# A change to a kernel

A Trainium2 kernel in raw Bass. Each change is traced through the code before it is run; then its result is given, and at the end why.

## The inputs

The reference program's inputs, by name, type and shape:

~~~text
L0_attn_x: float32 [2, 1024, 128]
L0_attn_w_down_q: float32 [64, 128]
L0_attn_w_down_kv: float32 [64, 128]
L0_attn_w_up_q: float32 [1024, 64]
L0_attn_w_up_k: float32 [1024, 64]
L0_attn_w_up_v: float32 [1024, 64]
L0_attn_w_out: float32 [128, 1024]
L0_attn_ln_scale: float32 [128]
L0_attn_ln_bias: float32 [128]
L0_ffn_gate_w: float32 [128, 8]
L0_ffn_gate_b: float32 [8]
L0_ffn_w1: float32 [8, 128, 512]
L0_ffn_b1: float32 [8, 512]
L0_ffn_w2: float32 [8, 512, 128]
L0_ffn_b2: float32 [8, 128]
L0_c: float32 [2, 128]
L0_wmod: float32 [128, 768]
~~~

## The kernel

This version passes the check below. Parts that the changes do not touch are left out, as marked.

~~~python
from contextlib import ExitStack
import numpy as np
import concourse.bass as bass
from concourse import mybir
ALU = mybir.AluOpType
ACT = mybir.ActivationFunctionType
AX = mybir.AxisListType
F32 = mybir.dt.float32
F32R = mybir.dt.float32r
I32 = mybir.dt.int32
P = 128
B, S, D = 2, 1024, 128
# ... lines 13 to 15 left out
HP = H // 2
NPAIR = B * HP
HALF = 512
NSTEP = 2 * TB
NGRP = NSTEP // 2
NMAX = 2 * TB
# ... lines 22 to 39 left out
def build(nc, t, out):
    ctx = ExitStack()
    with ctx:
# ... lines 43 to 70 left out
        at = [0]
        def part(size):
# ... lines 73 to 77 left out
        tmp = part(HALF)
# ... lines 79 to 88 left out
        hi_of, lo_of = (q_hi, k_hi), (q_lo, k_lo)
        one_row = sb("one_row", [P, P], F32R)
        neg_row = sb("neg_row", [P, 2, S], F32R)
        probs = sb("probs", [P, 4, 2, HALF])
# ... lines 93 to 111 left out
        g_tmp, g_abs = [probs[:, 2 + n, 0, :].rearrange("p (b m d) -> p b m d", b=B, m=2) for n in range(2)]
# ... lines 113 to 149 left out
        ps_s = pb("ps_s", (P, 4, HALF))
        ps_m = pb("ps_m", (P, 2, HALF))
        ps_o = pb("ps_o")
        ps_x = pb("ps_x")
        signals = {
            "cond_exp": "exp(-c) is there (scalar)",
            "cond_wide": "silu(c) as equal columns (vector)",
            "mod_product": "a part of the modulations is in PSUM (tensor)",
            "mod_copied": "and in SBUF (scalar)",
            "mod_scales": "1 is added to the scales (vector)",
            "gates": "the gates are kept away from zero (vector)",
            "residual": "a batch's x has its gated first block input (gpsimd)",
            "g_product": "half of the folded output weights is in PSUM (tensor)",
            "g_copied": "and in SBUF (scalar)",
            "g_gated": "one batch's, times its gate (gpsimd)",
            "var_ready": "variances of a batch's tokens, before the attention (vector)",
            "dev_ready": "their roots (scalar)",
            "inv_ready": "the inverse roots of batch 1's and its shifts (vector)",
            "norm0": "batch 0's x is normalised (vector)",
            "norm1": "batch 1's x is normalised (scalar)",
            "modulated": "a step of batch 1's modulation (gpsimd)",
            "tile_norm": "a tile's second normalisation, batch 0 (vector)",
            "tile_norm_1": "the same for batch 1 (scalar)",
            "features_T": "four tiles transposed (tensor)",
            "features": "and scaled and biased in SBUF (scalar)",
            "latent_product": "a part of the latents (tensor)",
            "latent_hi": "its upper bits (scalar)",
            "latent_lo": "its lower bits (batch 0: vector, batch 1: gpsimd)",
            "latent_copied": "batch 1: the whole of it is in SBUF (scalar)",
            "value_product": "a batch's latents with tokens on partitions (tensor)",
            "values": "and in SBUF (scalar)",
            "constants": "vector's constants",
            "tables": "gpsimd's constants",
            "pool_step": "gpsimd's steps that read each other",
            "vector_step": "vector's steps that read each other",
            "weights_split": "a step of the split of a pair's up projections (gpsimd)",
# ... lines 186 to 194 stand in the diff
            "pool_upper": "pair 1: its upper bits (scalar)",
            "pool_lower": "pair 1: its lower bits (gpsimd)",
            "max_product": "both heads' scores of 128 queries for the maxima (tensor)",
            "max_reduced": "their rows' maxima (vector)",
            "max_row": "both heads' maxima of half the queries, negated (vector)",
            "scores": "both heads' scores of a step, less the maximum (tensor)",
            "probs": "their probabilities (scalar)",
            "sums": "values times a step's probabilities, both heads (tensor)",
            "added": "a step is in the sums of probabilities (gpsimd)",
            "den_product": "a pair's denominators; half of the last pair's (tensor)",
            "den_read": "and read (scalar)",
            "den_columns": "half of the last pair's, queries on partitions (tensor)",
            "inverses": "denominators inverted (vector)",
            "sums_copied": "latent sums of half a pair are in SBUF (scalar)",
            "divided": "and divided (vector)",
            "out_product": "half a pair's share of the output (tensor)",
            "out_added": "and added to x (vector)",
            "var2_ready": "variances of batch 0's sums, then of batch 1's by halves (vector)",
            "inv2_step": "a step of batch 0's inverse roots (gpsimd)",
            "inv2_ready": "the inverse roots, batch 0's with their shifts (gpsimd)",
# ... lines 215 to 217 left out
            "norm2_T": "half of it transposed (tensor)",
            "norm2_features": "and in SBUF (scalar)",
            "logit_product": "a batch's logits (tensor)",
            "logits": "biased, less their maximum (vector)",
            "logit_exp": "their exponentials (scalar)",
            "counts": "running counts of the experts' tokens (vector)",
            "counts_before": "summed over partitions (tensor)",
            "weighted": "a batch's tokens times their score (vector)",
            "slots": "first a batch's slots, then its tiles' experts (vector)",
            "slots_T": "a tile of slots transposed (tensor)",
            "slots_in": "and in SBUF (scalar)",
            "hidden_product": "a tile's hidden layer (tensor)",
            "hidden": "with bias and relu (scalar)",
            "y_product": "a tile's outputs (tensor)",
            "y_copied": "and in SBUF (scalar, from tile T_DVE on vector with b2)",
            "finished": "times the gate, plus the tokens' x (vector)",
            "token_ids": "the tokens of a group's slots (vector)",
# ... lines 235 to 250 left out
        LAST = NPAIR - 1
        def n_step(p, st):
            return NSTEP * p + st + 1
# ... lines 254 to 266 left out
        def n_unit(q, u):
            return 4 * (q == 1) + u + 1 if q < 2 else 4 * (q - 1) + u + 1
        def n_up(q, u):
            return n_unit(q, u) + (4 if q >= 2 else 0)
        def uppers(q, n):
            return (s["pool_upper"], n - 4) if q == 1 else (s["upper"], n)
        def lowers(q):
            return (s["pool_lower"], 4) if q == 1 else (s["lower"], all_units(q))
        def all_units(q):
            return n_unit(q, 3)
# ... lines 277 to 281 left out
        def units_of_max(q, n):
            qt, kh = max_tile(n)
            return n_unit(q, max(UNITS.index((0, qt // 4)), UNITS.index((1, kh))))
# ... lines 285 to 289 left out
        T_BANK = [ps_s[:, 0, :], ps_s[:, 1, :], ps_m[:, 0, :], ps_m[:, 1, :]]
        C_BANK = [ps_s[:, 2, :], ps_s[:, 3, :], ps_s[:, 0, :], ps_s[:, 1, :],
                  ps_m[:, 0, :], ps_m[:, 1, :], ps_o[:], ps_x[:]]
        V_BANK = [ps_m[:, 0, :], ps_m[:, 0, :]]
# ... lines 294 to 299 stand in the diff
        count_bank = [ps_x[:], ps_m[:, 1, :]]
        def max_banks(q, n):
            return ps_s[:, 2 * (n % 2):2 * (n % 2) + 2, :] if q == 0 else ps_m[:]
        @block.tensor
        def _(pe):
            pe.wait_ge(s["cond_wide"], 1)
            pe.wait_ge(wmod_in, 16)
            for b in range(B):
                for n in range(2):
                    nc.tensor.matmul(ps_s[:, 2 * b + n, 0:3 * D], c_rep[:, b, :], wmod_sb[:, n * 3 * D:(n + 1) * 3 * D],
                                     start=True, stop=True).then_inc(s["mod_product"], 1)
            def folded():
                pe.wait_ge(vo_in, 32)
                for n, bank in enumerate((ps_m[:, 1, :], ps_o[:])):
# ... lines 314 to 335 left out
            def up(q, u):
                w, c = unit_columns(q, u)
                if u == 0:
                    pe.wait_ge(s["weights_split"], 2 * (q + 1))
                if q == 0 and u == 0:
                    pe.wait_ge(s["latent_lo"], 4)
                if q == 0 and u == 2:
                    pe.wait_ge(s["values"], 1)
                    pe.wait_ge(s["g_copied"], 2)
                if q == 1:
                    pe.wait_ge(s["lower"], n_unit(0, u))
# ... lines 347 to 353 stand in the diff
                src = (cq, ck)[w][:, b * S + c.start:b * S + c.stop]
                for twin, bank in enumerate(unit_banks(q, u)[0:2 if q < 2 else 1]):
                    for n, m in enumerate((wh, wl)):
                        ins = nc.tensor.matmul(bank, m[:, q % 2, w, twin, :], src, start=(n == 0), stop=(n == 1))
                ins.then_inc(s["up_product"], 1)
            def maxima(q, n):
                qt, kh = max_tile(n)
                pe.wait_ge(*uppers(q, units_of_max(q, n)))
                if q == 0 and n < 2:
                    pe.wait_ge(s["up_copied"], n + 1)
                ge(pe, s["max_reduced"], n - 1 if q == 0 else NMAX * q + n)
                bank = max_banks(q, n)
                for h in range(2):
# ... lines 367 to 373 stand in the diff
                ge(pe, s["probs"], n_step(p, st) - 2)
                if kt == 0:
                    pe.wait_ge(row_placed[half], 128 * (p + 1))
                if p > 0 and st == (5 if p == LAST else 3):
                    pe.wait_ge(s["den_read"], n_den(p - 1))
                if 0 < p < LAST and st in (11, 15):
                    pe.wait_ge(s["out_added"], n_part(p - 1, st == 15))
                if p == LAST and st == 13:
                    pe.wait_ge(s["out_added"], n_part(p - 1, 0))
                kc, qc = slice(kt * P, (kt + 1) * P), slice(half * HALF, (half + 1) * HALF)
# ... lines 384 to 393 stand in the diff
            def pv(p, st):
                half, kt = divmod(st, TB)
                pe.wait_ge(s["probs"], n_step(p, st))
                if kt == 0:
                    ge(pe, s["sums_copied"], 2 * p + half)
                for h in range(2):
                    ins = nc.tensor.matmul(ps_o[64 * h:64 * h + 64, :], c_all[:, (p // HP) * TB + kt, :], probs[:, st % 4, h, :],
                                           start=(kt == 0), stop=(kt == TB - 1))
                ins.then_inc(s["sums"], 1)
            def denominators(p, bank):
                for half in range(2):
                    wait_adds(pe, p, TB * half + TB - 1)
                    for h in range(2):
                        ins = nc.tensor.matmul(bank[quarter(2 * half + h), :], ones[:, 0:32], acc[:, buf(p, half), h, :],
                                               start=True, stop=True)
                ins.then_inc(s["den_product"], 1)
            def den_steps(st):
                half, kt = divmod(st, TB)
                for n in range(2):
                    for h in range(2):
                        ins = nc.tensor.matmul(ps_m[quarter(2 * h + n), half, :], ones[:, 0:32], probs[:, (st + n) % 4, h, :],
                                               start=(kt == 0), stop=(kt == TB - 2))
                if kt == TB - 2:
                    ins.then_inc(s["den_product"], 1)
            def den_columns(half):
                pe.wait_ge(s["den_read"], n_den(LAST, half))
                ge(pe, s["out_added"], n_part(LAST, 0) if half else 0)
                for n in range(4):
                    ins = nc.tensor.matmul(ps_m[:, 0, 2 * n:2 * n + 2], den[:, n * P:(n + 1) * P], head_row[:],
                                           start=True, stop=True)
                ins.then_inc(s["den_columns"], 1)
            def last_outputs(half):
                pe.wait_ge(s["sums_copied"], n_part(LAST, half))
                if half == 0:
                    pe.wait_ge(s["inverses"], n_den(LAST, 0))
                pe.wait_ge(s["out_added"], n_part(LAST, half) - 1)
                for n in range(4):
                    for h in range(2):
                        ins = nc.tensor.matmul(last_banks[half][h][:, n * P:(n + 1) * P],
                                               ou[rows(h), buf(LAST, half), n * P:(n + 1) * P],
                                               g_all[rows(h), LAST // HP, LAST % HP, :], start=True, stop=True)
                ins.then_inc(s["out_product"], 1)
            def outputs(p, half, bank):
                pe.wait_ge(s["divided"], n_part(p, half))
                if p % HP == 0 and half == 0:
                    pe.wait_ge(s["g_gated"], p // HP + 1)
                for n in range(4):
                    ins = nc.tensor.matmul(bank[:, n * P:(n + 1) * P], ou[:, buf(p, half), n * P:(n + 1) * P],
                                           g_all[:, p // HP, p % HP, :], start=True, stop=True)
                ins.then_inc(s["out_product"], 1)
# ... lines 444 to 451 left out
            up(0, 0)
            up(0, 1)
            values(0)
            folded()
            up(0, 2)
            up(0, 3)
            up(1, 0)
            up(1, 1)
            for n in range(NMAX):
                maxima(0, n)
                if n == 1:
                    up(1, 2)
                    up(1, 3)
# ... lines 465 to 475 left out
            def h2_features(b, g):
                pe.wait_ge(s["norm2"], g + 2 if b else 1)
                bank = ps_m[:, g, :] if b else ps_x[:]
                if b == 0:
                    pe.wait_ge(*lowers(LAST))
                    ge(pe, s["norm2_features"], g)
                elif g == 0:
                    pe.wait_ge(s["inverses"], n_den(LAST, 1))
                for n in range(4):
                    ins = nc.tensor.transpose(bank[:, n * P:(n + 1) * P], h2[:, TB * b + 4 * g + n, :], ident[:])
                ins.then_inc(s["norm2_T"], 1)
            def logits(b, halves):
                pe.wait_ge(s["norm2_features"], 2 * b + halves[-1] + 1)
                for n in range(4 * halves[0], 4 * halves[-1] + 4):
                    ins = nc.tensor.matmul(logit_bank[b][:, n * E:(n + 1) * E], h2T[:, n * P:(n + 1) * P], gw_sb[:],
                                           start=True, stop=True)
                if halves[-1]:
                    ins.then_inc(s["logit_product"], 1)
            def counts_before(b):
                pe.wait_ge(s["counts"], b + 1)
# ... lines 496 to 548 stand in the diff
            pv(LAST, NSTEP - 1)
            den_columns(1)
            def slots_T(i, k):
                g = k // GS
                if k == NA * GS:
                    pe.wait_ge(tile_in, 16)
                elif k % GS == 0 or k == NA * GS + 1:
                    pe.wait_ge(group_in[g % NR], 16 * (g // NR + 1))
                ge(pe, s["slots_in"], k)
                nc.tensor.transpose(ps_s[:, 2, 0:P], xs[g % NR][:, k % GS, 0:D], ident[:]).then_inc(s["slots_T"], 1)
            expert = {}
            def up_e(i, k):
# ... lines 561 to 567 left out
                for c in range(4):
                    ins = nc.tensor.matmul(ps_s[:, i % 2, c * P:(c + 1) * P], w1_sb[i][:, c * P:(c + 1) * P], xT[i % 2],
# ... lines 570 to 582 left out
            last_outputs(1)
            for k in range(NG * GS):
                up_e(k % NI, k)
                if k == T_LOG[1]:
                    logits(1, (1,))
# ... lines 588 to 594 left out
                if k in T_FEAT:
                    h2_features(1, T_FEAT.index(k))
                if k == T_LOG[0]:
                    logits(1, (0,))
                if k == T_CN:
                    counts_before(1)
            down_e((NG * GS - 1) % NI, NG * GS - 1)
        @block.scalar
        def _(act):
# ... lines 604 to 610 left out
            for n in range(4):
                act.wait_ge(s["mod_product"], n + 1)
                dst = mod[:, n // 2, 3 * (n % 2):3 * (n % 2) + 3, :].rearrange("p a d -> p (a d)")
                nc.scalar.copy(dst, ps_s[:, n, 0:3 * D]).then_inc(s["mod_copied"], 1)
# ... lines 615 to 623 left out
            def folded_out():
                for n, bank in enumerate((ps_m[:, 1, :], ps_o[:])):
                    act.wait_ge(s["g_product"], n + 1)
                    nc.scalar.copy(g_raw[:, n * HALF:(n + 1) * HALF], bank).then_inc(s["g_copied"], 1)
# ... lines 628 to 633 left out
            def latent_upper(n):
# ... lines 635 to 637 left out
                nc.scalar.copy((cq, ck)[w][:, c:c + HALF], C_BANK[n]).then_inc(s["latent_hi"], 1)
                if n >= 4:
                    nc.scalar.copy(latent_raw[n - 4], C_BANK[n][64:128, :]).then_inc(s["latent_copied"], 1)
            def values_out(b):
                act.wait_ge(s["value_product"], b + 1)
                nc.scalar.copy(c_all[:, TB * b:TB * b + TB, :].rearrange("p a l -> p (a l)"), V_BANK[b]).then_inc(s["values"], 1)
            def upper(q, u):
                w, c = unit_columns(q, u)
# ... lines 646 to 655 stand in the diff
            def expo(p, st):
                act.wait_ge(s["scores"], n_step(p, st))
                n = n_step(p, st) - 4
                if n > 0:
                    act.wait_ge(s["sums"], n)
                    if n <= NSTEP * LAST:
                        wait_adds(act, *divmod(n - 1, NSTEP))
                nc.scalar.activation(probs[:, st % 4, :, :], ps_s[:, 2 * (st % 2):2 * (st % 2) + 2, :], ACT.Exp,
                                     scale=SCALE).then_inc(s["probs"], 1)
            def o_out(p, half):
                act.wait_ge(s["sums"], NSTEP * p + TB * half + TB)
                ge(act, s["out_product"], n_part(p, half) - (2 if half else 4))
                nc.scalar.copy(ou[:, buf(p, half), :], ps_o[:]).then_inc(s["sums_copied"], 1)
            def den_out(p, bank, half=0):
                act.wait_ge(s["den_product"], n_den(p, half))
                ge(act, den_cols_in, 64 * p)
                ge(act, s["den_columns"], half)
                nc.scalar.copy(den[:], bank).then_inc(s["den_read"], 1)
# ... lines 674 to 677 left out
            def up_copy(u):
                act.wait_ge(s["up_product"], n_unit(1, u))
                straight, swapped = unit_banks(1, u)
                nc.scalar.copy(turn_a[u], straight)
                nc.scalar.copy(turn_b[u], swapped).then_inc(s["up_copied"], 1)
            def upper_1(u):
                w, c = unit_columns(1, u)
                act.wait_ge(s["pool_rotated"], u + 1)
                nc.scalar.copy(hi_of[w][:, 1, c], turn_a[u]).then_inc(s["pool_upper"], 1)
# ... lines 687 to 690 left out
            upper(0, 0)
            upper(0, 1)
            up_copy(0)
            upper(0, 2)
            up_copy(1)
            upper(0, 3)
# ... lines 697 to 715 left out
            def h2T_out(b, g):
                act.wait_ge(s["norm2_T"], 2 * b + g + 1)
                to = h2T[:, g * HALF:(g + 1) * HALF]
                if b and g:
                    act.wait_ge(mod_col_in, 32)
                    ins = nc.scalar.activation(to, ps_m[:, g, :], ACT.Identity, bias=mod_col[:, 0:1], scale=mod_col[:, 1:2])
                else:
                    ins = nc.scalar.copy(to, ps_m[:, g, :] if b else ps_x[:])
                ins.then_inc(s["norm2_features"], 1)
# ... lines 725 to 754 stand in the diff
                act.wait_ge(s["hidden_product"], k + 1)
                ge(act, s["y_product"], k - 1)
                for c in range(4):
                    ins = nc.scalar.activation(hid[i % 2][:, c * P:(c + 1) * P], ps_s[:, i % 2, c * P:(c + 1) * P], ACT.Relu,
                                               bias=b1_sb[i][:, c:c + 1])
                ins.then_inc(s["hidden"], 1)
            def slots_out(i, k):
                act.wait_ge(s["slots_T"], k + 1)
                ge(act, s["hidden_product"], k - 1)
                nc.scalar.copy(xT[i % 2], ps_s[:, 2, 0:P]).then_inc(s["slots_in"], 1)
            def y_out(i, k):
                act.wait_ge(s["y_product"], k + 1)
                nc.scalar.copy(ys[k % NY], Y_BANK[k % 3][:, 0:D]).then_inc(s["y_copied"], 1)
            slots_out(0, 0)
            for k in range(NA * GS):
# ... lines 770 to 776 left out
                if k == T_LOG[1]:
                    exp_logits(1)
# ... lines 779 to 784 left out
        def _(pool):
# ... lines 786 to 825 left out
            def residual(b, step):
# ... lines 827 to 830 left out
                else:
                    pool.wait_ge(s["residual"], 2 * b + 1)
                    V.tensor_tensor(x_sb[:, tb, :], x_sb[:, tb, :], h0[:, tb, :], ALU.add).then_inc(s["residual"], 1)
            def modulate(step):
# ... lines 835 to 840 left out
                V.tensor_tensor(hb, hb, wide(1, 1 - step), (ALU.mult, ALU.add)[step]).then_inc(s["modulated"], 1)
# ... lines 842 to 851 left out
            def turn_1(u):
# ... lines 853 to 860 left out
                V.tensor_tensor(a, a, b, ALU.add).then_inc(s["pool_rotated"], 1)
# ... lines 862 to 874 left out
            def add(p, st):
                half, kt = divmod(st, TB)
                pool.wait_ge(s["probs"], n_step(p, st))
                if kt == 1:
                    first = probs[:, (st - 1) % 4, :, :]
                    ge(pool, s["den_product"], n_den(p + half - 2))
                else:
                    first = acc[:, buf(p, half), :, :]
                    pool.wait_ge(s["added"], n_add(p, st) - 1)
                V.tensor_tensor(acc[:, buf(p, half), :, :], first, probs[:, st % 4, :, :], ALU.add).then_inc(s["added"], 1)
# ... lines 885 to 895 left out
            def modulate_2(step):
# ... lines 897 to 901 left out
                V.tensor_tensor(hb, hb, wide(0, 4 - step), (ALU.mult, ALU.add)[step]).then_inc(s[("norm2_scaled", "norm2")[step]], 1)
# ... lines 903 to 913 left out
            for p in range(LAST):
                for st in range(NSTEP):
# ... lines 916 to 923 left out
                    if st == 0 and 1 <= p <= 4:
                        pool.wait_ge(s["added"], n_add(p - 1, NSTEP - 1))
# ... lines 926 to 931 left out
            def place(k):
# ... lines 933 to 945 left out
        def _(dve):
# ... lines 947 to 976 left out
            def normalise(dst, src, tiles):
                for k in tiles:
                    ins = V.tensor_scalar(dst[:, k, :], src[:, k, :], mv[:, k, 0:1], sd[:, 0, k:k + 1],
                                          ALU.subtract, ALU.mult)
                    if dst is hn:
# ... lines 982 to 999 left out
            mod_now = lambda m: ps_s[:, 0:1, m * D:(m + 1) * D].to_broadcast([P, TB, D])
            then(V.scalar_tensor_tensor(out=hb, in0=mod_now(1), scalar=1.0, in1=hb, op0=ALU.add, op1=ALU.mult))
            then(V.tensor_tensor(hb, hb, mod_now(0), ALU.add))
# ... lines 1003 to 1013 left out
            def turn(q, u):
                w, c = unit_columns(q, u)
                straight, swapped = unit_banks(q, u)
                n = n_unit(q, u)
                dve.wait_ge(s["up_product"], n_up(q, u))
                V.tensor_tensor(straight, straight, cos_sb[:, c], ALU.mult).then_inc(s["turned"], 1)
                part = tmp[:, 0:c.stop - c.start]
                ge(dve, s["rotated"], n - 1)
                V.tensor_tensor(part, swapped, sin_sb[:, c], ALU.mult).then_inc(s["turned"], 1)
                dve.wait_ge(s["turned"], 2 * n)
                V.tensor_tensor(straight, straight, part, ALU.add).then_inc(s["rotated"], 1)
            def turn_cos(q, u):
                straight, swapped = unit_banks(q, u)
                dve.wait_ge(s["swapped"], n_swap(q, u))
                V.tensor_tensor(straight, straight, cos_sb[:, unit_columns(q, u)[1]], ALU.mult).then_inc(s["turned"], 1)
            def turn_sin(q, u):
                straight, swapped = unit_banks(q, u)
                V.tensor_tensor(swapped, swapped, sin_sb[:, unit_columns(q, u)[1]], ALU.mult).then_inc(s["turned"], 1)
            def turn_sum(q, u):
# ... lines 1033 to 1043 stand in the diff
                dve.wait_ge(s["max_product"], NMAX * q + n + 1)
                ge(dve, s["max_row"], 2 * q + n // TB - 1)
                V.reduce_max(mx[:, :, kh, qt], max_banks(q, n), AX.X).then_inc(s["max_reduced"], 1)
            def neg_max(q, half):
                dve.wait_ge(s["max_reduced"], NMAX * q + TB * (half + 1))
                ge(dve, row_placed[half], 128 * q)
                V.tensor_reduce(nm[:, half, :, :], mx[:, :, :, 4 * half:4 * half + 4].rearrange("p h k t -> p h t k"),
                                AX.X, ALU.max, negate=True).then_inc(s["max_row"], 1)
# ... lines 1052 to 1060 left out
            V.scalar_tensor_tensor(out=gates, in0=g_tmp, scalar=-1.0, in1=gates,
                                   op0=ALU.add, op1=ALU.mult).then_inc(s["gates"], 1)
            dve.wait_ge(rot_in, 32)
            turn(0, 0)
            for u in range(1, 4):
                turn(0, u)
                lower(0, u - 1)
            lower(0, 3)
            for n in range(8):
                reduce_max(0, n)
# ... lines 1071 to 1075 left out
            neg_max(0, 0)
            for n in range(8, NMAX):
                reduce_max(0, n)
            neg_max(0, 1)
            def recip(p):
                dve.wait_ge(den_cols_in, 64 * p + 64)
                V.reciprocal(rc[:], denc[:]).then_inc(s["inverses"], 1)
            def divide(p, half):
                dve.wait_ge(inv_in, 64 * p + 64)
                dve.wait_ge(s["sums_copied"], 2 * p + half + 1)
                o = ou[:, buf(p, half), :]
                V.tensor_tensor(o, o, rr[:, half, :], ALU.mult).then_inc(s["divided"], 1)
            def out_add(p, half, bank):
                dve.wait_ge(s["out_product"], n_part(p, half))
                if p % HP == 0 and half == 0:
                    dve.wait_ge(s["residual"], 2 * (p // HP) + 2)
                k = (p // HP) * TB + 4 * half
                xt = x_sb[:, k:k + 4, :]
                V.tensor_tensor(xt, xt, bank.rearrange("p (t d) -> p t d", d=D), ALU.add).then_inc(s["out_added"], 1)
            def recip_last(half):
                dve.wait_ge(s["den_columns"], half + 1)
                V.reciprocal(rc_col[:, half, :], ps_m[:, 0, 0:8]).then_inc(s["inverses"], 1)
            def out_add_last(half):
                dve.wait_ge(s["out_product"], n_part(LAST, half))
                dve.wait_ge(s["inverses"], n_den(LAST, half))
                for h in range(2):
                    for n in range(4):
                        xt = x_sb[:, TB + 4 * half + n, :]
                        ins = V.scalar_tensor_tensor(out=xt, in0=last_banks[half][h][:, n * P:(n + 1) * P],
                                                     scalar=rc_col[:, half, 2 * n + h:2 * n + h + 1], in1=xt,
                                                     op0=ALU.mult, op1=ALU.add)
# ... lines 1107 to 1123 left out
            def block_out(half):
# ... lines 1125 to 1137 left out
                V.tensor_tensor(h2[:, ts, :], h2[:, ts, :], wide(3), ALU.add).then_inc(s["norm2"], 1)
                dve.wait_ge(s["norm2"], 2)
            def block_rows():
# ... lines 1141 to 1144 left out
                then(V.tensor_tensor(h2[:, ts, :], h2[:, ts, :], wide(3), ALU.add))
# ... lines 1146 to 1149 left out
            def judge(b):
# ... lines 1151 to 1155 left out
                then(V.tensor_tensor(r[2], by_tok(logit_bank[b][:, 0:TB * E]), row(gb_sb[:]), ALU.add))
                then(V.reduce_max(rs[:, 0, :], r[2], AX.X))
                V.tensor_tensor(r[0], r[2], tok(rs[:, 0, :]), ALU.subtract).then_inc(s["logits"], 1)
            def choose(b):
                r = [by_tok(rt[b][:, n, :]) for n in range(8)]
                dve.wait_ge(s["logits"], b + 1)
                then(V.scalar_tensor_tensor(out=r[4], in0=r[0], scalar=0.0, in1=row(rev[:]), op0=ALU.is_equal, op1=ALU.mult))
                then(V.reduce_max(rs[:, 4, :], r[4], AX.X))
# ... lines 1164 to 1166 left out
                then(V.scalar_tensor_tensor(out=r[6], in0=r[5], scalar=-2.0, in1=r[1], op0=ALU.mult, op1=ALU.add))
                V.reciprocal(rs[:, 2, :], rs[:, 1, :])
                then(V.reduce_max(rs[:, 5, :], r[6], AX.X))
# ... lines 1170 to 1173 left out
                then(V.reduce_max(rs[:, 6, :], r[7], AX.X))
                then(V.tensor_tensor(rs[:, 9, :], rs[:, 6, :], rs[:, 8, :], ALU.add))
                then(V.tensor_tensor(rs[:, 11, :], rs[:, 9, :], rs[:, 4, :], ALU.min))
                one_hot, count = rt[b][:, 8, :], rt[b][:, 9, :]
                then(V.tensor_tensor(by_exp(one_hot), rev[:].unsqueeze(2).to_broadcast([P, E, TB]),
                                     rs[:, 11, :].unsqueeze(1).to_broadcast([P, E, TB]), ALU.is_equal))
                V.tensor_tensor_scan(count, again[:], one_hot, 0.0, ALU.mult, ALU.add).then_inc(s["counts"], 1)
# ... lines 1181 to 1184 left out
                then(V.tensor_tensor(rs[:, 10, :], rs[:, 7, :], rs[:, 5, :], ALU.add))
# ... lines 1186 to 1190 left out
            def find_slots(b):
                one_hot, count, at = rt[b][:, 8, :], rt[b][:, 9, :], rt[b][:, 10, :]
                dve.wait_ge(s["counts_before"], b + 1)
# ... lines 1194 to 1197 left out
                then(V.tensor_tensor_scan(cn[:, 3, :], ones_sq[:, 0:E], cn[:, 2, :], 0.0, ALU.mult, ALU.add))
                then(V.tensor_tensor(cn[:, 4, :], cn[:, 3, :], cn[:, 2, :], ALU.subtract))
                then(V.scalar_tensor_tensor(out=cn[:, 5, :], in0=cn[:, 4, :], scalar=float(P), in1=before,
                                            op0=ALU.mult, op1=ALU.add))
                then(V.tensor_tensor(by_exp(at), by_exp(count), cn[:, 5, :].unsqueeze(2).to_broadcast([P, E, TB]), ALU.add))
                then(V.tensor_tensor(at, at, one_hot, ALU.mult))
                then(V.reduce_sum(rs[:, 0, :], at.rearrange("p (e t) -> p t e", e=E), AX.X))
                V.tensor_scalar_add(slot[:, b * TB:(b + 1) * TB], rs[:, 0, :], -1.0).then_inc(s["slots"], 1)
                scaled(b)
                then(V.tensor_tensor(cmp3[:], cn[:, 3, :].unsqueeze(2).to_broadcast([P, E, NSL]),
                                     tix[:].unsqueeze(1).to_broadcast([P, E, NSL]), ALU.is_le))
# ... lines 1209 to 1247 stand in the diff
            recip(p - 1)
            find_slots(0)
            divide(p - 1, 0)
            divide(p - 1, 1)
            out_add(p - 1, 0, ps_s[:, 3, :])
            out_add(p - 1, 1, ps_x[:])
# ... lines 1254 to 1261 left out
            def y_out(i, k):
# ... lines 1263 to 1265 left out
                V.tensor_tensor(y, Y_BANK[k % 3][:, 0:D], b2_sb[i], ALU.add).then_inc(s["y_copied"], 1)
                finish(k)
            def finish(k):
# ... lines 1269 to 1271 left out
                V.tensor_tensor(y, y, xs[k // GS % NR][:, k % GS, D + PAD:ROW], ALU.add).then_inc(s["finished"], 1)
# ... lines 1273 to 1300 left out
        def _(sp):
# ... lines 1302 to 1304 left out
            def max_rows(q, half):
                sp.wait_ge(s["max_row"], 2 * q + half + 1)
                if q >= 2:
                    sp.wait_ge(s["scores"], n_step(q - 2, TB * half + TB - 1))
# ... lines 1309 to 1360 left out
            max_rows(0, 0)
            max_rows(0, 1)
            weights(3)
            for p in range(NPAIR):
# ... lines 1365 to 1371 stand in the diff
                    den_cols(p - 1, (0, 1))
                    inv_rows(p - 1, (0, 1))
                    inv_spread(p - 1, (0, 1))
                if p < LAST:
# ... lines 1376 to 1420 left out
def layout(i):
    def up(w):
        w = np.asarray(w).reshape(HP, 2, DH // 2, 2, LAT).transpose(0, 4, 1, 3, 2)
        w = np.stack([w, w[:, :, :, ::-1]], 2).reshape(HP, LAT, 2, P)
        return np.concatenate([w, w], 1)
    cos, sin = tables()
    f = lambda a: np.ascontiguousarray(np.asarray(a))
    return {
# ... lines 1429 to 1434 left out
        "wqk": f(np.stack([up(i["L0_attn_w_up_q"]), up(i["L0_attn_w_up_k"])], 2)),
# ... lines 1436 to 1455 left out
~~~

## The check

Each version is built for the chip and then run in the instruction-level simulator with its race detector on. The run must end, and the outputs must be finite and agree with the reference within bounds. A version can fail by a data race, a semaphore race, a deadlock, NaN or inf, wrong values, a read of memory that it has not written, or a refusal by the build. The simulator fills memory that was never written with NaN and refuses most reads of bytes that still belong to an earlier tile. The race detector takes semaphore waits and drains, with what follows from them, as order. Queue order serves between TensorE's matmuls and transposes, except in the row-tile case below; on another engine it does not order a compute instruction's write after an earlier compute instruction's read, whatever the distance. It also counts as data races, when nothing orders them, two engines on one PSUM bank and 32-partition quadrant, reads included; two matmuls from different row tiles of one tiling mode into one bank and quadrant; and two Pool instructions in which different Q7 cores both read or both write the same 16 partitions, the cores being counted from each operand's start partition. A wait on an engine's compute instruction covers its earlier compute instructions. Most reads of SBUF or PSUM bytes last written under another tensor's name are refused, padding included.

## Change 1, to the kernel above

~~~diff
--- before.py
+++ after.py
@@ -186,9 +186,9 @@
             "up_product": "a part of q or k and its swapped twin are in PSUM (tensor)",
             "turned": "a product with cos or sin (vector)",
             "swapped": "its halves of 32 rows changed places, in SBUF (scalar)",
-            "rotated": "their sum: a part of the rotated q or k, in PSUM (vector)",
+            "rotated": "their sum: a part of the rotated q or k, in PSUM (pair 0) or SBUF (vector)",
             "upper": "its upper bits (scalar)",
-            "lower": "its lower bits; its banks are free (vector)",
+            "lower": "its lower bits; its place is free (vector)",
             "up_copied": "pair 1: a part and its twin are in SBUF (scalar)",
             "pool_turned": "pair 1: a product with cos or sin (gpsimd)",
             "pool_rotated": "pair 1: their sum (gpsimd)",
@@ -294,6 +294,8 @@
         U_BANKS = [(ps_s[:, 0, :], ps_s[:, 1, :]), (ps_s[:, 2, :], ps_s[:, 3, :]), (ps_m[:, 0, :], ps_m[:, 1, :]), (ps_o[:], ps_x[:])]
         def unit_banks(q, u):
             return U_BANKS[u] if q < 2 else (ps_x[:], tmp)
+        def turned_at(q, u):
+            return U_BANKS[u][0] if q < 2 else tmp
         last_banks = [(ps_m[:, 0, :], ps_x[:]), (ps_x[:], ps_m[:, 1, :])]
         Y_BANK = [ps_s[:, 3, :], ps_o[:], ps_x[:]]
         logit_bank = [ps_x[:], ps_m[:, 0, :]]
@@ -347,7 +349,7 @@
                 if q == 2 and u == 0:
                     pe.wait_ge(s["latent_copied"], 4)
                 elif q >= 2:
-                    pe.wait_ge(s["lower"], n_unit(q, u) - 1)
+                    pe.wait_ge(s["rotated"], n_unit(q, u) - 1)
                 if q == HP and u == 0:
                     pe.wait_ge(s["latent_lo"], 8)
                 b = q // HP
@@ -367,7 +369,8 @@
                     ins = nc.tensor.matmul(bank[:, h, :], q_hi[rows(h), q % 3, qt * P:(qt + 1) * P],
                                            k_hi[rows(h), q % 3, kh * HALF:(kh + 1) * HALF], start=True, stop=True)
                 ins.then_inc(s["max_product"], 1)
-            def score(p, st):
+            def score(p, st, between=None):
+                at, q, n = between or (0, 0, 0)
                 half, kt = divmod(st, TB)
                 if st == 0:
                     pe.wait_ge(*lowers(p))
@@ -384,10 +387,14 @@
                 bank = [ps_s[:, 2 * (st % 2) + h, :] for h in range(2)]
                 for h in range(2):
                     nc.tensor.matmul(bank[h], k_hi[rows(h), p % 3, kc], q_hi[rows(h), p % 3, qc], start=True, stop=False)
+                if at == 1:
+                    maxima(q, n)
                 for h in range(2):
                     nc.tensor.matmul(bank[h], k_lo[rows(h), p % 3, kc], q_hi[rows(h), p % 3, qc], start=False, stop=False)
                 for h in range(2):
                     nc.tensor.matmul(bank[h], k_hi[rows(h), p % 3, kc], q_lo[rows(h), p % 3, qc], start=False, stop=False)
+                if at == 3:
+                    maxima(q, n)
                 for h in range(2):
                     ins = nc.tensor.matmul(bank[h], one_row[rows(h), :], neg_row[rows(h), p % 2, qc], start=False, stop=True)
                 ins.then_inc(s["scores"], 1)
@@ -496,53 +503,69 @@
                 last_tile = rt[b][:, 9, :].rearrange("p (e t) -> p e t", e=E)[:, :, TB - 1]
                 nc.tensor.matmul(count_bank[b][:, 0:E], tri[:], last_tile, start=True, stop=True)
                 nc.tensor.matmul(count_bank[b][:, E:2 * E], ones_sq[:], last_tile, start=True, stop=True).then_inc(s["counts_before"], 1)
-            for p in range(NPAIR):
-                for g in range(NGRP):
-                    if p < LAST:
-                        maxima(p + 1, 2 * g)
-                    score(p, 2 * g)
-                    score(p, 2 * g + 1)
-                    if p < LAST:
-                        maxima(p + 1, 2 * g + 1)
-                    if p == LAST - 1:
-                        if g in (2, 3):
-                            h2_features(0, g - 2)
-                        if g == 4:
-                            logits(0, (0, 1))
-                    if p == LAST and g == 1:
-                        pe.wait_ge(s["max_reduced"], NMAX * NPAIR)
-                    if p == LAST and g > 0:
-                        pe.wait_ge(s["probs"], n_step(p, 2 * g - 1))
-                        den_steps(2 * g - 2)
-                    if p + 2 <= LAST and g % 2:
-                        up(p + 2, g // 2)
-                    for n in (2 * g - 2, 2 * g - 1):
-                        if n >= 0:
-                            pv(p, n)
-                        elif p > 0:
-                            pv(p - 1, NSTEP + n)
-                    if p == LAST:
-                        if g == 3:
-                            counts_before(0)
-                        if g in (1, 5):
-                            pe.wait_ge(s["probs"], n_step(p, 2 * g + 1))
-                        if g == 1:
-                            denominators(p - 1, ps_s[:, 2, :])
-                        if g == 5:
-                            outputs(p - 1, 0, ps_s[:, 3, :])
-                            outputs(p - 1, 1, ps_x[:])
-                            den_columns(0)
-                        if g == 6:
-                            last_outputs(0)
+            def values_of(p, first, count):
+                for n in range(first, first + count):
+                    if n >= 0:
+                        pv(p, n)
                     elif p > 0:
-                        if g in (0, 4, 6):
-                            pe.wait_ge(s["probs"], n_step(p, 2 * g + 1))
-                        if g == 0:
-                            denominators(p - 1, ps_s[:, 2, :])
-                        if g == 4:
-                            outputs(p - 1, 0, ps_s[:, 3, :])
-                        if g == 6:
-                            outputs(p - 1, 1, ps_s[:, 3, :])
+                        pv(p - 1, NSTEP + n)
+            def odd_group(p, g):
+                if p == 0 or g not in (5, 7):
+                    maxima(p + 1, 2 * g)
+                score(p, 2 * g)
+                score(p, 2 * g + 1, (1, p + 1, 2 * g + 1))
+                if p == LAST - 1 and g == 3:
+                    h2_features(0, 1)
+            def even_group(p, g):
+                if p == 0 and g == 0:
+                    pe.wait_ge(s["max_reduced"], NMAX - 1)
+                score(p, 2 * g, (3, p + 1, 2 * g))
+                score(p, 2 * g + 1)
+                maxima(p + 1, 2 * g + 1)
+                if p == LAST - 1 and g == 2:
+                    h2_features(0, 0)
+                if p == LAST - 1 and g == 4:
+                    logits(0, (0, 1))
+                if p + 2 <= LAST:
+                    up(p + 2, g // 2)
+                values_of(p, 2 * g - 4, 4)
+                if p > 0 and g == 0:
+                    pe.wait_ge(s["probs"], n_step(p, 2 * g + 1))
+                    denominators(p - 1, ps_s[:, 2, :])
+                if p > 0 and g in (4, 6):
+                    maxima(p + 1, 2 * g + 2)
+                    pe.wait_ge(s["probs"], n_step(p, 2 * g + 1))
+                    outputs(p - 1, g // 2 - 2, ps_s[:, 3, :])
+            def last_group(g):
+                p = LAST
+                score(p, 2 * g)
+                score(p, 2 * g + 1)
+                if g == 1:
+                    pe.wait_ge(s["max_reduced"], NMAX * NPAIR)
+                if g > 0:
+                    pe.wait_ge(s["probs"], n_step(p, 2 * g - 1))
+                    den_steps(2 * g - 2)
+                    values_of(p, 2 * g - 2, 2)
+                else:
+                    values_of(p, -4, 4)
+                if g == 3:
+                    counts_before(0)
+                if g in (1, 5):
+                    pe.wait_ge(s["probs"], n_step(p, 2 * g + 1))
+                if g == 1:
+                    denominators(p - 1, ps_s[:, 2, :])
+                if g == 5:
+                    outputs(p - 1, 0, ps_s[:, 3, :])
+                    outputs(p - 1, 1, ps_x[:])
+                    den_columns(0)
+                if g == 6:
+                    last_outputs(0)
+            for p in range(LAST):
+                for g in range(0, NGRP, 2):
+                    even_group(p, g)
+                    odd_group(p, g + 1)
+            for g in range(NGRP):
+                last_group(g)
             pe.wait_ge(s["probs"], NSTEP * NPAIR)
             den_steps(NSTEP - 2)
             pv(LAST, NSTEP - 2)
@@ -646,10 +669,10 @@
                 act.wait_ge(s["rotated"], n_unit(q, u))
                 if q >= 3:
                     act.wait_ge(s["scores"], n_step(q - 3, NSTEP - 1))
-                nc.scalar.copy(hi_of[w][:, q % 3, c], unit_banks(q, u)[0]).then_inc(s["upper"], 1)
+                nc.scalar.copy(hi_of[w][:, q % 3, c], turned_at(q, u)).then_inc(s["upper"], 1)
             def swap(q, u):
                 act.wait_ge(s["up_product"], n_up(q, u))
-                act.wait_ge(s["rotated"], n_unit(q, u) - 1)
+                act.wait_ge(s["lower"], n_unit(q, u) - 1)
                 for j in range(4):
                     ins = nc.scalar.copy(tmp[quarter(j), :], ps_x[quarter(j ^ 1), :])
                 ins.then_inc(s["swapped"], 1)
@@ -725,30 +748,35 @@
             def exp_logits(b):
                 act.wait_ge(s["logits"], b + 1)
                 nc.scalar.activation(rt[b][:, 1, :], rt[b][:, 0, :], ACT.Exp).then_inc(s["logit_exp"], 1)
-            for p in range(NPAIR):
+            for p in range(LAST):
                 for g in range(NGRP):
-                    if p > 0 and g == (2 if p == LAST else 1):
-                        den_out(p - 1, ps_s[:, 2, :])
-                    if g == 5 and p == LAST:
-                        den_out(p, ps_m[:, 0, :])
-                    if g == 1 and 2 <= p + 1 <= LAST:
-                        upper(p + 1, 3)
-                    if g in (3, 5, 7) and p + 2 <= LAST:
-                        upper(p + 2, g // 2 - 1)
+                    if g % 2 == 0 and p + 2 <= LAST:
+                        swap(p + 2, g // 2)
                     expo(p, 2 * g)
                     expo(p, 2 * g + 1)
-                    if g % 2 and p + 2 <= LAST:
-                        swap(p + 2, g // 2)
                     if g == 0 and p > 0:
                         o_out(p - 1, 1)
+                        den_out(p - 1, ps_s[:, 2, :])
                     if g == 4:
                         o_out(p, 0)
+                    if g % 2 == 0 and p + 2 <= LAST:
+                        upper(p + 2, g // 2)
                     if p == HP + 2 and g in (3, 4, 5, 6):
                         h2_rows(range(2 * g - 6, 2 * g - 4))
                     if p == LAST - 1 and g in (2, 3):
                         h2T_out(0, g - 2)
-                    if p == LAST and g == 0:
-                        exp_logits(0)
+            for g in range(NGRP):
+                if g == 2:
+                    den_out(LAST - 1, ps_s[:, 2, :])
+                if g == 5:
+                    den_out(LAST, ps_m[:, 0, :])
+                expo(LAST, 2 * g)
+                expo(LAST, 2 * g + 1)
+                if g == 0:
+                    o_out(LAST - 1, 1)
+                    exp_logits(0)
+                if g == 4:
+                    o_out(LAST, 0)
             den_out(LAST, ps_m[:, 1, :], 1)
             o_out(LAST, 1)
             def hidden(i, k):
@@ -1033,11 +1061,11 @@
                 straight, swapped = unit_banks(q, u)
                 n = n_unit(q, u)
                 dve.wait_ge(s["turned"], 2 * n)
-                V.tensor_tensor(straight, straight, swapped, ALU.add).then_inc(s["rotated"], 1)
+                V.tensor_tensor(turned_at(q, u), straight, swapped, ALU.add).then_inc(s["rotated"], 1)
             def lower(q, u):
                 w, c = unit_columns(q, u)
                 dve.wait_ge(s["upper"], n_unit(q, u))
-                V.tensor_tensor(lo_of[w][:, q % 3, c], unit_banks(q, u)[0], hi_of[w][:, q % 3, c].bitcast(F32),
+                V.tensor_tensor(lo_of[w][:, q % 3, c], turned_at(q, u), hi_of[w][:, q % 3, c].bitcast(F32),
                                 ALU.subtract).then_inc(s["lower"], 1)
             def reduce_max(q, n):
                 qt, kh = max_tile(n)
@@ -1209,39 +1237,34 @@
                 then(V.reduce_sum(tcount[:], cmp3[:].rearrange("p e t -> p t e"), AX.X))
                 V.tensor_scalar(eid[:, b * NSL:(b + 1) * NSL], tcount[:], float(E - 1), None, ALU.min).then_inc(s["slots"], 1)
                 dve.wait_ge(s["slots"], 2 * b + 2)
-            for p in range(NPAIR):
-                for g in range(NGRP):
-                    if g == 5 and 1 <= p < LAST:
-                        out_add(p - 1, 0, ps_s[:, 3, :])
-                    if g == 7 and 1 <= p < LAST:
-                        out_add(p - 1, 1, ps_s[:, 3, :])
-                    if p < LAST:
-                        reduce_max(p + 1, 2 * g)
-                    q, u = (p + 2, g // 2 - 1) if g > 1 else (p + 1, 3)
-                    if 2 <= q <= LAST:
-                        if g % 2:
-                            lower(q, u)
-                        else:
-                            turn_cos(q, u)
-                            turn_sin(q, u)
-                    if p < LAST:
-                        reduce_max(p + 1, 2 * g + 1)
-                        if g % 4 == 3:
-                            neg_max(p + 1, g // 4)
-                    if 2 <= q <= LAST and g % 2 == 0:
-                        turn_sum(q, u)
-                    if 0 < p < LAST:
-                        if g == 1:
-                            recip(p - 1)
-                        if g == 3:
-                            divide(p - 1, 0)
-                        if g == 5:
-                            divide(p - 1, 1)
+            for p in range(LAST):
+                for g in range(0, NGRP, 2):
+                    u = g // 2
+                    reduce_max(p + 1, 2 * g)
+                    if 2 <= p + 1 and g == 0:
+                        lower(p + 1, 3)
+                    if p + 2 <= LAST and g > 0:
+                        lower(p + 2, u - 1)
+                    if p > 0 and g == 2:
+                        recip(p - 1)
+                    reduce_max(p + 1, 2 * g + 1)
+                    if p > 0 and g in (4, 6):
+                        divide(p - 1, u - 2)
+                    if p + 2 <= LAST:
+                        turn_cos(p + 2, u)
+                        turn_sin(p + 2, u)
+                        turn_sum(p + 2, u)
                     if p == HP + 1:
                         if g in (2, 4):
                             block_stats(T0[2 * g - 4:2 * g])
                         if g == 6:
                             block_norm(T0)
+                    reduce_max(p + 1, 2 * g + 2)
+                    if p > 0 and g in (4, 6):
+                        out_add(p - 1, u - 2, ps_s[:, 3, :])
+                    reduce_max(p + 1, 2 * g + 3)
+                    if g in (2, 6):
+                        neg_max(p + 1, g // 4)
             p = LAST
             judge(0)
             choose(0)
@@ -1365,7 +1388,7 @@
                 if p > 0:
                     max_rows(p, 1)
                     if p == LAST:
-                        sp.wait_ge(s["rotated"], all_units(LAST))
+                        sp.wait_ge(s["lower"], all_units(LAST))
                         sp.wait_ge(s["weights_split"], 2 * NPAIR)
                         sp.wait_ge(s["g_gated"], B)
                         expert_weights(0, E)
~~~

### Trace

1. The hunks, in order.
 - Comments: wording of two signals only.
 - `turned_at`: for q >= 2 the rotated part lives in `tmp` (SBUF), not `ps_x`.
 - `up`: the wait moves from `lower` to `rotated`, bank `ps_x`.
 - `score`: `maxima` may run between its matmuls, banks `ps_m` against `ps_s`.
 - Tensor loop: split into even, odd and last groups. `pv` comes in fours, and `up` moves to even groups.
 - Scalar: `upper` reads `tmp`; `swap` waits on `lower`; the order of `swap`, `expo`, `den_out` and `upper` changes.
 - Vector: `turn_sum` writes `tmp`, `lower` reads it, and the loop is reordered.
 - Sync: waits `lower` instead of `rotated` for the last pair.

2. Constants used: `n_step` is 16p+st+1, and g runs 0..7. Sixteen maxima per pair follow from NSTEP = 16.

3. Is `ps_x` free when `up` overwrites it? Its readers for unit n-1 are `swap` (scalar), then `turn_cos`, which waits `swapped`, then `turn_sum`, which increments `rotated`. The wait `rotated >= n_unit(q,u)-1` therefore covers all three. Later readers now use `tmp`. For q=2, u=0 the wait is `latent_copied >= 4`; its fourth increment is the second copy from `C_BANK[7]`, which is `ps_x`. Where `up_copy(3)` sits relative to it is in lines left out.

4. Is `tmp` free when `swap` overwrites it? Unit n-1 is read by `upper` and then `lower`, and `lower` waits `upper >= n_unit`. `swap` waits `lower >= n_unit-1`, so both reads are done. For q=2, u=0 the value is 4, met after `lower(0, 3)`, which follows all `turn(0,u)` uses of `tmp`. The read `turned_at(q,u)` in `upper` waits `rotated`.

5. Operands. `turn_sum` reads one PSUM and one SBUF tensor, and writes over its `tmp` input at identical addresses, after `turned >= 2n`. The fp32 two-tensor form has no two-port mode by the Trainium skill's VectorE page, so no split-half overlap arises. `lower` now has two SBUF inputs, `tmp` and `hi_of`, both over 128 partitions from quadrant 0. Legal.

6. First trip, p=0, g=0. Tensor waits `max_reduced >= 15`, so maximum 14 has left `ps_s` banks 0,1 before score 0 writes them. `maxima(1,0)` then waits 16, which frees banks 2,3 before score 1. `maxima(1,1)` waits 17: vector's `reduce_max(1,0)`, its first loop instruction. Scores 0,1 wait for no probabilities. Then `up(2,0)` runs. Scalar starts with `swap(2,0)` on it, then expo 0. No cycle in the printed lines.

7. Does the earlier `up(p+2,0)` (g=0 rather than 1) outrun `weights_split >= 2(p+3)`? The splits stand in left-out gpsimd lines. Printed are `weights(3)` issued ahead of the pair loop and two buffers by `q % 2`, consistent with pair p+2 being split before pair p begins. This cannot be settled from the page.

8. Middle trip, p=3, g=0. Scalar blocks in `swap(5,0)` for `up(5,0)` and `lower(4,3)`. Tensor reaches `up(5,0)` after score(3,1), which waits probs 48, the last expo of pair 2. `maxima(4,0)` needs `upper(4,3)`, done by scalar at p=2, g=6. Vector runs `reduce_max(4,0)`, then `lower(4,3)`, whose upper is already done. So `swap` proceeds. Then expo(3,0) waits sums 45, which is pv(2,12). `values_of(3,-4,4)` issues it after `up`, with no newer probability needed. `denominators` then waits expo 1, and `den_out` waits it, in that order. Score 3 waits `den_read`, earlier on scalar.

9. Do the groups of four `pv` starve `expo`? expo 4 and 5 at g=2 need sums of steps 0 and 1, issued at g=2 after `up(p+2,1)`. Before that, tensor needs only expo 3. expo 6,7 need steps 2,3, in the same group. At g=4, steps 4..7 serve expo 8..11 and `o_out(p,0)`. At g=6, `pv` of step 8 waits `sums_copied >= 2p+1`, given at g=4. The lag of four is exactly enough.

10. g=4, p>0. Vector: reduce 8, `lower`, reduce 9, `divide`, turns, reduce 10, `out_add`, reduce 11. Tensor: maxima 8, 9, `up`, pv, `maxima` 10, wait expo 9, outputs into `ps_s[:,3,:]`. Score 11 waits `out_added`, which needs reduce 10 first, and maxima 10 was issued early for just that. Maxima 11 comes after, inside score 11. Group 6 repeats this with 14 and score 15. The odd group's `g not in (5, 7)` avoids duplicates, so all sixteen run in order. `neg_max` at g=2 and 6 follows reductions 7 and 15.

11. Can maxima between score matmuls spoil accumulation? They write `ps_m`, with head h in its own bank; scores keep their own `ps_s` bank per head. By the Trainium skill's PSUM page, `first_mm` clears bits only in its own bank. Each bank keeps one row tile per use.

12. `recip` at g=2 depends on `den_out` at g=0 and the sync chain; `divide` comes at g=4. Sync reaches `max_rows(p,1)` first, whose `max_row` was signalled in pair p-1. Closed by that order.

13. WAR on `hi_of[q%3]`: `upper(p+2,u)` waits `scores` of pair p-1, step 15, already issued; `lower` follows `upper`.

14. Pair LAST-1: `h2_features(0,0)` waits `lowers(LAST)`, met at vector's g=0 `lower(p+1,3)`. Its `h2T_out(0,0)` follows expo 4,5, whose sums are issued after the transposes at g=2. `h2_features(0,1)` at g=3 then waits on that. No loop.

15. Last pair: `values_of(p,-4,4)` at g=0 finishes pair LAST-1; g=1 gives steps 0,1 before expo 4. The `max_reduced` wait still precedes `den_steps` into `ps_m`. `den_out` at g=2 precedes expo 4, and score 5 waits `den_read`. Sync now waits `lower`, covering the last reads of `tmp` before expert weights are loaded.

16. Weighing: the riskiest new access is `swap` overwriting `tmp`, closed by `act.wait_ge(s["lower"], n_unit(q, u) - 1)`. No fault follows from the printed lines. The remaining risk is a hang if a hidden split of weights comes after an add of its own pair, or some hidden order lost by the earlier first unit. The forecast is a pass.

Verdict before the run: it passes the check (chance of passing: 77 in 100).

### Result

The version passed the check. It also gave the right result on a Trainium2 chip.

## Why change 1 passed

A near version failed with a data race:

~~~text
PsumBankConflict: PSUM bank conflict (core 0): PE WRITE(ps_s) and the earlier DVE READ(ps_s) both use PSUM bank 0, partitions 0-31, and nothing orders them: the earlier instruction is DVE instruction #148 and engine PE is only synchronized with DVE instructions through #147.
Prior Instruction I-9758 : DVE TensorReduce wait:S[s_max_product]>=15 out=[dt.float32@mx_set+7:[[32, 128], [16, 2]]] in=[dt.float32@ps_s_set:[[2048, 128], [512, 2], [1, 512]]] op=AluOpType.max axis=AxisListType.X  update:S[s_max_reduced]++1
[cut]
~~~

From that version to this one:

~~~diff
--- before.py
+++ after.py
@@ -518,4 +518,6 @@
                     h2_features(0, 1)
             def even_group(p, g):
+                if p == 0 and g == 0:
+                    pe.wait_ge(s["max_reduced"], NMAX - 1)
                 score(p, 2 * g, (3, p + 1, 2 * g))
                 score(p, 2 * g + 1)
~~~

The weakest place is the first score of pair 0. Maxima of pair 0 use `ps_s[:, 2 * (n % 2):2 * (n % 2) + 2, :]`, so maximum 14 sits in banks 0 and 1, which score 0 writes next. The kernel before the change ran `maxima(p + 1, 2 * g)` ahead of `score(p, 2 * g)`; for pair 1, maximum 0, that waits `max_reduced >= 16`. `score(p, 2 * g, (3, p + 1, 2 * g))` moves this wait behind score 0's first matmuls.

What remains ahead is the wait of `maxima(0, 15)`, `n - 1` = 14, which covers the reductions of maxima 0 to 13. The near version's message agrees: the prior instruction waits `s_max_product]>=15`, so it is the reduction of maximum 14, and the tensor engine is ordered only through the one before it. The two added lines wait `NMAX - 1` = 15 and cover that read.

Banks 2 and 3 stay safe because `maxima(1, 0)`, now inside score 0, waits 16 before score 1. Later pairs keep their maxima in `ps_m`.

The rule is the skill page's, that two engines must not be in one PSUM bank and quadrant at once; the message applies it.

The trace in hindsight. Step 6 decided it: with `max_reduced >= 15`, "maximum 14 has left `ps_s` banks 0,1 before score 0 writes them", and the wait for 16 frees banks 2 and 3. The near version's message confirms that very read. Step 16 ranks `swap` over `tmp` as riskiest; its wait on `lower` is sound, but no shown run tested its removal.

One statement is false, without harm to the forecast: step 8 says that `maxima(4,0)` needs `upper(4,3)`. The kernel before the change ran `maxima(p + 1, 2 * g)` ahead of score 0, while scalar reached `upper(p + 1, 3)` only at g=1, behind expo 0, which waits for score 0. Had the maximum needed that part, that kernel would have deadlocked, and it passes. Step 7, on `weights_split`, was a guess over left-out lines, and step 3 left the order of `up_copy(3)` open; the passing run settles both for the simulator. Step 15's view that the expert weights land on `tmp` rests on unseen lines; that `expert_weights(0, E)` follows the wait on `lower` is printed.

To carry over. When an operation whose wait also protected its successor is moved behind or into that successor, work out which earlier wait now stands ahead of the first write to each PSUM bank, and whether its count covers that bank's last reader, above all on the first trip.
